# A change to a kernel

A Trainium2 kernel in raw Bass. Each change is traced through the code before it is run; then its result is given, and at the end why.

## The kernel

This version passes the check below. Parts that the changes do not touch are left out, as marked.

~~~python
from contextlib import ExitStack
import numpy as np
import concourse.bass as bass
from concourse import mybir
ALU = mybir.AluOpType
ACT = mybir.ActivationFunctionType
F32 = mybir.dt.float32
BF16 = mybir.dt.bfloat16
U16 = mybir.dt.uint16
U32 = mybir.dt.uint32
AX = mybir.AxisListType
P = 128
NB = 16
T = 128
C = 128
BANK = 512
QB = 4
QT = QB * T
# ... lines 19 to 21 left out
MD = 256
MC = MD // P
DS = 16
DR = 8
XPM = 2 * DS + DR
M_IN = 0
M_XP = M_IN + 2 * MD
M_DT = M_XP + MC * XPM
M_CB = M_DT + MD
M_DB = M_CB + MC
M_NW = M_DB + MC
M_NB = M_NW + 1
# ... lines 34 to 39 left out
def quadratic():
    quad = 1.0 / 3 - 3.0 / 8 * TINY
    root = quad ** 0.5
    shift = (-0.5 + 9.0 / 64 * TINY ** 2) / (2 * root)
    return root, shift, 1.0 - TINY ** 3 / 128 - shift ** 2
# ... lines 45 to 48 left out
    def sb(self, name, shape, dt=F32):
        return self.ctx.enter_context(self.nc.sbuf_tensor(f"{self.tag}_{name}", shape, dt))
# ... lines 51 to 67 left out
def ln_stats(dve, chain, tiles, stats, mv, mv_ready):
    for j, t in enumerate(tiles):
        last = dve.bn_stats(stats[:, j, :], t)
    chain.link(last)
    for j in range(len(tiles)):
        last = dve.bn_aggr(mv[:, j, :], stats[:, j, :])
    last.then_inc(mv_ready, 1)
# ... lines 75 to 79 left out
def ln_apply(dve, srcs, outs, mv, rstd):
    for j, (s, o) in enumerate(zip(srcs, outs)):
        last = dve.tensor_scalar(o, s, mv[:, j, 0:1], rstd[:, j:j + 1], ALU.subtract, ALU.mult)
    return last
class Weights:
    def __init__(self, nc, ctx, tag, w_dram, rows_dram=None):
        self.tag, self.w_dram, self.rows_dram = tag, w_dram, rows_dram
        self.W = ctx.enter_context(nc.sbuf_tensor(tag + "_W", [P, w_dram.shape[1]], F32))
# ... lines 88 to 96 left out
def load_constants(nc, k, x, cst):
    with ExitStack() as ctx:
# ... lines 99 to 101 left out
        with nc.Block() as block:
            @block.sync
            def _(sp):
                sp.dma_start(k["X"][:, :, :], x).then_inc(loaded, 16)
                sp.dma_start(k["ident"][:, :], cst["mats"][:, 0:P]).then_inc(loaded, 16)
# ... lines 107 to 109 left out
            def _(dve):
                dve.memset(k["neghalf"][:, :], -0.5).then_inc(cast, 1)
                dve.memset(k["vertex"][:, :], quadratic()[1]).then_inc(cast, 1)
                dve.memset(k["tiny"][:, :], TINY).then_inc(cast, 1)
                dve.wait_ge(loaded, 64)
                dve.tensor_copy(k["identb"][:, :], k["ident"][:, :]).then_inc(cast, 1)
# ... lines 116 to 118 left out
def mamba_phase(nc, k, w_dram, taps_dram, next_weights):
    R, ident, neghalf = k["R"], k["ident"], k["neghalf"]
    NQ = NB // QB
    NK = MC * DS
    LAG = 3
    PROJECT_AT = LAG + 8
    OUT_AT = LAG + 10
    SLOTS = 4
    STEPS = 2 * MC
    NC = DS // 2
    H_SLOTS = 6
    rows_dram = nc.dram_tensor("m_rows_dram", [2, 2 * DS, QT], F32)
    with ExitStack() as ctx:
# ... lines 132 to 135 left out
        hT = s.sb("hT", [P, QB, T + 3])
        taps = s.sb("taps", [P, MC, 4, P])
        convw = s.sb("convw", [P, MC, 4, P])
        v = s.sb("v", [XPM, QT])
        ab = s.sb("ab", [P, MC, QT])
        rl = s.sb("rl", [P, MC, QT])
        se = s.sb("se", [P, MC, QT])
        small = s.sb("small", [P, MC, QT])
        center = s.sb("center", [P, QB])
        zs = s.sb("zs", [P, 3, MC, QT])
        u = s.sb("u", [P, 3, MC, QT])
        dt = s.sb("dt", [P, 2, MC, QT])
        dtu1 = s.sb("dtu1", [P, 2, QT])
        dBu1 = s.sb("dBu1", [P, 4, QT])
# ... lines 150 to 155 stand in the diff
        stats = s.sb("stats", [P, QB, 6])
        mv = s.sb("mv", [P, QB, 2])
        rstd = s.sb("rstd", [P, QB])
        ps = s.banks()
# ... lines 160 to 170 stand in the diff
        cols = lambda lay, a, n: Wp[:, lay, a:a + n]
        inw = [cols(lay, M_IN, 2 * MD) for lay in range(2)]
        xpw = [cols(lay, M_XP, MC * XPM).rearrange("p (k c) -> p k c", k=MC) for lay in range(2)]
        dtw = [cols(lay, M_DT, MD) for lay in range(2)]
        al = [cols(lay, M_AL, MC * DS).rearrange("p (k c) -> p k c", k=MC) for lay in range(2)]
        outw = Ws[:, M_OUT - M_WP:M_OUT - M_WP + MC * C].rearrange("p (k c) -> p k c", k=MC)
        tokens = lambda t: t.rearrange("p (b t) -> p b t", b=QB)
# ... lines 178 to 191 stand in the diff
            eng.wait_ge(q["a_done"], n)
            return ring_bank(n)
        held = [None]
        layer_slot = lambda j: (j + 1) // NQ % 2
        def ahead_tensor(pe, ar, w, i, j, to, three):
            if w == "turn":
                pe.wait_ge(q["xn_ready"], j + 1)
                bank = ar.fill(pe)
                for b in range(QB):
# ... lines 201 to 207 stand in the diff
                if tap == 0:
                    held[0] = ar.fill(pe)
# ... lines 210 to 249 stand in the diff
                act.activation(se[:, i, :], ab[:, i, :], ACT.Exp, scale=-1.0).then_inc(q["se_ready"], 1)
# ... lines 251 to 258 stand in the diff
                if j >= 1:
                    act.wait_ge(q["dA0_ready"], DS * j)
                    act.wait_ge(q["dA1_ready"], DS * j)
                act.activation(dt[:, to, i, :], se[:, i, :], ACT.Ln, bias=1.0).then_inc(q["log_ready"], 1)
            elif w == "apply":
                act.wait_ge(q["center_ready"], j + 1)
                for b in range(QB):
                    ins = act.activation(xn[:, b, :], R[:, quad * QB + b, :], ACT.Identity, bias=center[:, b:b + 1], scale=rstd[:, b:b + 1])
                ins.then_inc(q["xn_ready"], 1)
        def ahead_pool(pool, w, i, j, to, three):
            if w == "convw":
                pool.wait_ge(q["w_loaded"], 32 * max((j + 1) // NQ, 1))
                by_tap = inw[layer_slot(j)][:, 0:MD].rearrange("p (c e) -> p c e", c=MC).unsqueeze(2)
                pool.tensor_tensor(convw[:, :, :, :], taps[:, :, :, :], bc(by_tap, [P, MC, 4, P]), ALU.mult).then_inc(q["convw_ready"], 1)
            elif w == "rstd":
# ... lines 274 to 280 stand in the diff
            if w == "stats":
                ln_stats(dve, ch, tiles, stats, mv, q["mv_ready"])
            elif w == "center":
                dve.wait_ge(q["rstd_ready"], j + 1)
                dve.wait_ge(q["mv_ready"], j + 1)
                for b in range(QB):
                    ins = dve.tensor_scalar(center[:, b:b + 1], mv[:, b, 0:1], rstd[:, b:b + 1], -1.0, ALU.mult, ALU.mult)
# ... lines 288 to 306 stand in the diff
        in_order = [w for turn in sorted(AHEAD) for w in AHEAD[turn]]
        def decay(act, layer):
            if layer:
                act.wait_ge(q["w_loaded"], 32 * layer)
            count = max(layer, 1)
            act.activation(A[:, layer % 2, :, :], al[layer % 2], ACT.Exp).then_inc(q["exp_neg"], 1)
            act.wait_ge(q["exp_neg"], count)
            act.mul(A[:, layer % 2, :, :], A[:, layer % 2, :, :], -1.0).then_inc(q["A_ready"], 1)
        def load_ahead(sp, layer):
            sp.dma_start(Wp[:, layer % 2, :], w_dram[bass.ds(layer, 1), :, 0:M_WP].rearrange("l p w -> (l p) w")).then_inc(q["w_loaded"], 16)
            sp.dma_start(taps[:, :, :, :], taps_dram[bass.ds(layer, 1), :, :, :].rearrange("l c k e -> (l c) k e").partition_broadcast(P)).then_inc(q["w_loaded"], 16)
        def load_rows(sp, chunk, half):
            pair = 2 * (chunk % (DS // 2))
            src = rows_dram[half, :, :].rearrange("(k n) t -> k n t", k=2)[:, pair:pair + 2, :].rearrange("k n t -> k (n t)")
            sp.dma_start(rows[:, chunk % SLOTS, :, :], src.partition_broadcast(P)).then_inc(rows_in[chunk % SLOTS], 16)
        def rows_there(eng, g):
            chunk = g // STEPS
            if chunk >= 2:
# ... lines 325 to 334 stand in the diff
            END = QUADS * NK
            schedule = {}
            for j in range(ahead):
                for turn in sorted(AHEAD):
# ... lines 339 to 347 stand in the diff
                    def load_late(layer):
                        sp.dma_start(Ws[:, :], w_dram[bass.ds(layer, 1), :, M_WP:M_W].rearrange("l p w -> (l p) w")).then_inc(q["ws_loaded"], 16)
                    load_late(0)
                    for chunk in range(2, QUADS * NC):
                        f, m = divmod(chunk, NC)
# ... lines 353 to 359 stand in the diff
                            sp.wait_ge(q["a_used"], projected(f - 1))
                            load_late(layer)
                        if quad == 1 and m == 0 and layer == ML - 1:
                            next_weights.start(sp)
                        if chunk >= SLOTS:
# ... lines 365 to 371 stand in the diff
                    sp.wait_ge(q["ws_loaded"], 16 * ML)
                @block.vector
                def _(dve):
                    ch = Chain(dve, q["dve_step"])
                    def input_term(g):
                        f, i = divmod(g, NK)
                        if i % STEPS == 0:
                            rows_there(dve, g)
                        if i == 0 and f >= 1:
                            dve.wait_ge(q["dtu0_ready"], f)
                        if g >= MC:
                            dve.wait_ge(q["scan_done"], g - MC + 1)
# ... lines 384 to 390 stand in the diff
                    def output(f, c):
                        if f % NQ == 0 and c == 0:
                            dve.wait_ge(q["ws_loaded"], 16 * (f // NQ + 1))
                        dve.wait_ge(q["acc_done"], NK * (f + 1) - MC + c + 1)
                        dve.scalar_tensor_tensor(ps[:, c, :], u[:, f % 3, c, :], Ws[:, M_D - M_WP + c:M_D - M_WP + c + 1], ps[:, c, :], ALU.mult, ALU.add).then_inc(q["skipped"], 1)
                    def gate(f, c):
                        dve.wait_ge(q["skipped"], MC * f + c + 1)
                        dve.tensor_tensor(y[:, c, :], ps[:, c, :], zs[:, f % 3, c, :], ALU.mult).then_inc(q["y_ready"], 1)
                    input_term(0)
                    for g in range(END + OUT_AT + 1):
                        f, i = g // NK - 1, g % NK
                        if f >= 0 and i == LAG + 1:
                            output(f, 0)
                            output(f, 1)
                            gate(f, 0)
                            gate(f, 1)
                        if f >= 0 and i == OUT_AT:
                            dve.wait_ge(q["a_used"], projected(f) - 1)
                            dve.wait_ge(q["a_done"], projected(f))
                            tiles = R[:, f % NQ * QB:(f % NQ + 1) * QB, :]
                            out = ring_bank(projected(f)).rearrange("p (b c) -> p b c", b=QB)
                            dve.tensor_tensor(tiles, out, tiles, ALU.add).then_inc(q["a_used"], 1)
                        if g + 1 < END and (g + 1) % MC == 0:
                            input_term(g + 1)
                        if g < END:
                            scan(g)
                        for w, i, j in prepared(g):
                            if w == "stats" and j >= NQ - 1:
                                dve.wait_ge(q["a_used"], projected(j + 1 - NQ))
                            ahead_vector(dve, ch, w, i, j, (j + 1) % 2, (j + 1) % 3, (j + 1) % NQ)
                @block.gpsimd
                def _(pool):
                    def input_term(g):
# ... lines 424 to 429 stand in the diff
                            pool.wait_ge(q["scan_done"], g - 4 * MC + 1)
                        pool.tensor_tensor(term_of(g), dtu1[:, f % 2, :], row_of(g, 0), ALU.mult).then_inc(q["dbu1_done"], 1)
                    for g in range(1, 1 + 2 * MC, MC):
                        input_term(g)
                    for g in range(END):
                        pool.wait_ge(q["scan_done"], g + 1)
                        if g % STEPS == 0:
                            rows_there(pool, g)
                        if g >= 6:
                            pool.wait_ge(q["acc_done"], g - 5)
                        pool.tensor_tensor(hc[:, g % 6, :], h[:, g % H_SLOTS, :], row_of(g, 1), ALU.mult).then_inc(q["hc_done"], 1)
                        if g % MC == 0 and g + 5 < END:
                            input_term(g + 5)
                        for w, i, j in prepared(g):
# ... lines 444 to 446 left out
                def _(act):
                    def decays(g):
                        f, i = divmod(g, NK)
                        if f and i == 0 and f % NQ == 0:
                            act.wait_ge(q["A_ready"], f // NQ)
                        if i < MC and f >= 1:
                            act.wait_ge(q["dt_ready"], MC * (f - 1) + i + 1)
# ... lines 454 to 467 stand in the diff
                            ahead_scalar(act, w, i, j, (j + 1) % 2, (j + 1) % 3, (j + 1) % NQ)
                @block.tensor
                def _(pe):
                    ar = Ring(ps, RING_BANKS, q["a_done"], q["a_used"])
                    def summed(g):
                        f, i = divmod(g, NK)
                        pe.wait_ge(q["hc_done"], g + 1)
                        if f >= 1 and i < MC:
                            pe.wait_ge(q["y_ready"], MC * (f - 1) + i + 1)
                        pe.matmul(ps[:, g % MC, :], ident[:, :], hc[:, g % 6, :], start=(i < MC), stop=(i >= NK - MC)).then_inc(q["acc_done"], 1)
                    def project(f):
                        if f % NQ == 0:
                            pe.wait_ge(q["ws_loaded"], 16 * (f // NQ + 1))
                        pe.wait_ge(q["y_ready"], MC * (f + 1))
                        bank = ar.fill(pe)
                        for b in range(QB):
# ... lines 484 to 492 stand in the diff
                            if w == "in" and j % NQ == NQ - 1 and i == 0:
                                pe.wait_ge(q["w_loaded"], 32 * ((j + 1) // NQ))
                            if w == "conv" and j % NQ == NQ - 1 and i == 0:
                                pe.wait_ge(q["convw_ready"], (j + 1) // NQ)
                            ahead_tensor(pe, ar, w, i, j, (j + 1) % 2, (j + 1) % 3)
            s.barrier()
        with nc.Block(no_gpsimd_drain=True) as block:
            @block.sync
# ... lines 501 to 507 stand in the diff
                    load_rows(sp, chunk, 0)
                for slot in range(2):
                    sp.wait_ge(rows_in[slot], 16)
            @block.vector
# ... lines 512 to 522 stand in the diff
            def _(pool):
                for w, i in in_order:
                    ahead_pool(pool, w, i, 0, 0, 0)
            @block.scalar
            def _(act):
                act.wait_ge(q["w_loaded"], 32)
                decay(act, 0)
                for w, i in in_order:
                    ahead_scalar(act, w, i, 0, 0, 0, 0)
            @block.tensor
            def _(pe):
                ar = Ring(ps, RING_BANKS, q["a_done"], q["a_used"])
                pe.wait_ge(q["w_loaded"], 32)
                for w, i in in_order:
                    if w == "conv" and i == 0:
                        pe.wait_ge(q["convw_ready"], 1)
                    ahead_tensor(pe, ar, w, i, 0, 0, 0)
        s.barrier()
        all_layers()
class Ring:
    def __init__(self, ps, banks, done, used):
        self.ps, self.banks, self.done, self.used, self.n = ps, banks, done, used, 0
    def fill(self, pe):
        if self.n >= len(self.banks):
            pe.wait_ge(self.used, self.n - len(self.banks) + 1)
        self.n += 1
        return self.ps[:, self.banks[(self.n - 1) % len(self.banks)], :]
# ... lines 550 to 557 left out
ATT_SEMS = "scores_done scores_used probs_ready pt_done pt_used pv_done o_used".split()
def att_tensor(pe, q, ps, a, H, dh, G, mask, score_banks=(0, 1, 6), others=None, before_scores=None, before_values=None):
    NS = len(score_banks)
    def scores(h):
        bank = ps[:, score_banks[h % NS], :]
# ... lines 563 to 572 left out
    def transposed(h):
# ... lines 574 to 576 left out
        for b in range(QB):
            ins = pe.transpose(ps[:, PT_BANKS[h % 2], b * T:(b + 1) * T], a["prob"][:, h % NPR, b, 0:T], a["ident"][:, :])
        ins.then_inc(q["pt_done"], 1)
    def weighted(h):
        g, slot = h % G, (h // G) % 2
# ... lines 582 to 586 left out
        bank = ps[:, O_BANKS[slot], 0:QB * G * (dh + 1)].rearrange("p (b g d) -> p b g d", b=QB, g=G)
# ... lines 588 to 602 left out
def att_scalar(act, q, ps, a, H, scale, width, others=None):
    def to_sbuf(h):
# ... lines 605 to 607 left out
        act.copy(a["pT"][:, h % 2, :], ps[:, PT_BANKS[h % 2], :]).then_inc(q["pt_used"], 1)
    for h in range(H):
        act.wait_ge(q["scores_used"], h + 1)
        pr = a["prob"][:, h % NPR, :, 0:width]
        act.activation(pr, pr, ACT.Exp, scale=scale).then_inc(q["probs_ready"], 1)
# ... lines 613 to 617 left out
def att_vector(dve, chain, q, ps, a, H, dh, G, null=None, score_banks=(0, 1, 6), others=None):
    NS = len(score_banks)
    def finish(i):
# ... lines 621 to 624 left out
        if null is not None:
            dve.wait_ge(q["null_out"], i + 1)
            chain.link(dve.tensor_tensor(a["otmp"][:, :, :, :], o, null["part"][:, i % 2, :, :].unsqueeze(2), ALU.add))
# ... lines 628 to 630 left out
        dve.tensor_tensor(out, o[:, :, :, 0:dh], bc(a["rec"][:, :, 0:G].unsqueeze(3), [P, QB, G, dh]), ALU.mult).then_inc(q["o_used"], 1)
    done = 0
    for h in range(H):
# ... lines 634 to 648 left out
        dve.tensor_tensor(a["prob"][:, h % NPR, :, 0:T], s, bc(mx.unsqueeze(2), [P, QB, T]), ALU.subtract).then_inc(q["scores_used"], 1)
# ... lines 650 to 661 left out
def attention_phase(nc, k, d, kind):
    X, ident, neghalf = k["X"], k["ident"], k["neghalf"]
    H, dh, G = dict(cross0=(8, 16, 4), causal=(16, 8, 8), cross1=(16, 64, 1))[kind]
    scale = float(dh) ** -0.5
    HD = H * dh
    NC = HD // P
# ... lines 668 to 673 left out
    with ExitStack() as ctx:
# ... lines 675 to 701 left out
        ps = s.banks()
# ... lines 703 to 711 left out
        if kind == "cross1":
            a_ring = lambda: Ring(ps, (6, 7), q["a_done"], q["a_used"])
            hs = BANK // dh
            def schedule(now, before):
# ... lines 716 to 730 left out
                order = [w for h in range(-1, H + 1) for w in work[h] if w[0] != "y"]
# ... lines 732 to 735 left out
        def load_context(sp, quad):
            sp.dma_start(ctq[:, :, :], d["ctx"][:, :, bass.ds(quad * QT, QT)]).then_inc(q["ctx_loaded"], 16)
            if kind == "cross0":
                sp.dma_start(mrow[:, :], d["mask_r"][bass.ds(quad * QT, QT)].partition_broadcast(P)).then_inc(q["ctx_loaded"], 16)
        with nc.Block(no_gpsimd_drain=True) as block:
# ... lines 741 to 754 left out
            def _(dve):
                dve.memset(a["vo"][:, :, :, dh:dh + 1], 1.0).then_inc(q["init"], 1)
                if kind == "cross1":
                    dve.memset(nv[:, dh:dh + 1], 1.0).then_inc(q["init"], 1)
                    dve.memset(kz4[64:128, :, 0, :], 0.0).then_inc(q["init"], 1)
# ... lines 760 to 762 left out
                    dve.tensor_tensor(by_head(qn[:, :]), by_head(wq), bc(nk[:, :].unsqueeze(1), [P, H, dh]), ALU.mult).then_inc(q["dve_step"], 1)
                    dve.wait_ge(q["dve_step"], 1)
                    dve.tensor_reduce(wqn[:, :], by_head(qn[:, :]), AX.X, ALU.add).then_inc(q["init"], 1)
            @block.gpsimd
            def _(pool):
                if kind == "cross1":
                    pool.memset(kz4[0:64, :, 1, :], 0.0).then_inc(q["init"], 1)
        s.barrier()
        def run(quad, now, before, more=False):
            norms = (2 if kind == "cross1" else 1) if before else 0
            if kind == "cross1":
                order, work, at = schedule(now, before)
                null["at"] = lambda h: at[("n", 0)]
            with nc.Block(no_gpsimd_drain=True) as block:
                ahead = [] if before else d["ahead"]
                if KC == 2 and more or ahead:
                    @block.sync
                    def _(sp):
# ... lines 781 to 789 left out
                        else:
                            sp.wait_ge(q["a_used"], max(n for w, n in at.items() if w[0] in "kv"))
# ... lines 792 to 799 left out
                if kind == "cross1":
                    @block.tensor
                    def _(pe):
                        ar = a_ring()
                        def do(w):
# ... lines 805 to 809 left out
                            if w[0] == "y":
                                if ar.n:
                                    pe.wait_ge(q["a_used"], ar.n)
# ... lines 813 to 834 left out
                            ins.then_inc(q["a_done"], 1)
# ... lines 836 to 851 left out
                    def _(act):
                        ar = a_ring()
# ... lines 854 to 877 left out
                else:
                    @block.tensor
                    def _(pe):
                        ar, dr = a_ring(), d_ring()
                        if before:
                            project_out(pe, dr.fill(pe)).then_inc(q["d_done"], 1)
# ... lines 884 to 889 left out
                        ins.then_inc(q["a_done"], 1)
# ... lines 891 to 899 left out
                        pe.matmul(kring.fill(pe), wq, xT[:, :], start=True, stop=True).then_inc(kring.done, 1)
# ... lines 901 to 905 left out
                        ar.drained(pe)
# ... lines 907 to 918 left out
                        ins.then_inc(q["a_done"], 1)
                    if now:
                        @block.scalar
                        def _(act):
                            ar = a_ring()
                            act.copy(xT[:, :], ar.take(act)).then_inc(q["a_used"], 1)
                            if kind == "causal":
                                act.activation(kT[:, :], ar.take(act), ACT.Identity, bias=bk).then_inc(q["a_used"], 1)
                                act.activation(a["qT"][:, 0, :], ar.take(act), ACT.Identity, bias=bq).then_inc(q["a_used"], 1)
                            att_scalar(act, q, ps, a, H, scale, width)
                            act.copy(a["oT"][:, 0, :], ar.take(act)).then_inc(q["a_used"], 1)
                @block.gpsimd
                def _(pool):
                    def norm(j):
                        ln_rstd(pool, QB, mv, rstd, neghalf, 1e-6 if j + 1 < norms else 1e-5, q["mv_ready"], j + 1, q["pool_step"], j + 1, q["rstd_ready"])
                    if kind == "cross1" and now:
                        for h in range(H):
# ... lines 936 to 938 left out
                            pool.tensor_tensor(null["part"][:, h % 2, :, :], bc(a["prob"][:, h % NPR, :, T:T + 1], [P, QB, dh + 1]),
                                               bc(nv[:, :].unsqueeze(1), [P, QB, dh + 1]), ALU.mult).then_inc(q["null_out"], 1)
# ... lines 941 to 946 left out
                def _(dve):
# ... lines 948 to 950 left out
                    last = quad * QB - QB if now else quad * QB
# ... lines 952 to 997 left out
                    if kind != "cross1":
                        def split(h):
                            dve.tensor_scalar(a["kz"][:, h, :], kT[:, :], head(h), None, ALU.mult).then_inc(q["kz_ready"], 1)
# ... lines 1001 to 1031 left out
def join_phase(nc, k, tag, normf_dram=None):
    X, R, neghalf = k["X"], k["R"], k["neghalf"]
    NQ = NB // QB
    own = normf_dram is not None
    first = NQ if own else 0
    with ExitStack() as ctx:
# ... lines 1038 to 1046 left out
        order = ([("S", 0), ("S", 1), ("A", 0), ("S", 2), ("A", 1), ("S", 3), ("A", 2), ("J", 0), ("A", 3)] if own else [("J", 0)])
# ... lines 1048 to 1091 left out
FL, FH, FD, FHID, FHC = 2, 8, 64, 341, 3
# ... lines 1093 to 1098 left out
def local_phase(nc, k, w_dram, rows_dram, rot_dram):
    X, R, ident, neghalf, shift = k["X"], k["R"], k["ident"], k["neghalf"], k["shift"]
    H, dh, HD = FH, FD, FH * FD
    NC = HD // P
    with ExitStack() as ctx:
        s = Scope(nc, ctx, "f")
        W = s.sb("W", [P, F_W])
# ... lines 1106 to 1115 left out
        hT = s.sb("hT", [P, QT])
# ... lines 1117 to 1128 left out
        ps = s.banks()
# ... lines 1130 to 1145 left out
                dve.tensor_copy(R[:, :, :], X[:, :, :]).then_inc(q["init"], 1)
# ... lines 1147 to 1163 left out
        def vector_order(steps):
            order, held = [], []
# ... lines 1166 to 1174 left out
        def run(quad, now, before):
# ... lines 1176 to 1178 left out
            last = quad * QB - QB if now else quad * QB
            kz4 = a["kz"][:, :, :].rearrange("p (c e) t -> p c e t", e=2)
            with nc.Block(no_gpsimd_drain=True) as block:
                @block.tensor
                def _(pe):
                    ar, dr = a_ring(), d_ring()
                    def turn(tile_of):
# ... lines 1186 to 1242 left out
                def _(act):
                    ar = a_ring()
# ... lines 1245 to 1361 left out
                        dve.tensor_tensor(tab[:, 2 * w, :], rot[:, 2 * w, :], sc, ALU.mult).then_inc(q["init"], 1)
                        dve.tensor_tensor(tab[:, 2 * w + 1, 0:half], rot[:, 2 * w + 1, 0:half], sc[:, half:dh], ALU.mult).then_inc(q["init"], 1)
                        dve.tensor_tensor(tab[:, 2 * w + 1, half:dh], rot[:, 2 * w + 1, half:dh], sc[:, 0:half], ALU.mult).then_inc(q["init"], 1)
# ... lines 1365 to 1370 left out
QH = 512
# ... lines 1372 to 1378 left out
def abs_quantile(nc, k, s, tag, a, n, buf, small, ones, ps):
# ... lines 1380 to 1387 left out
    W = 256
# ... lines 1389 to 1495 left out
def quantised_mlp_phase(nc, k, weights, out):
    X, ident, neghalf = k["X"], k["ident"], k["neghalf"]
    N1, N2 = NB * T, QHC * NB * T
    with ExitStack() as ctx:
        s = Scope(nc, ctx, "q")
        W = weights.W
# ... lines 1502 to 1506 left out
        NQ = NB // QB
        xq = s.sb("xq", [P, NQ, QB, C])
        hT = s.sb("hT", [P, NQ, QT])
        hq = s.sb("hq", [P, N1], BF16)
        G = s.sb("G", [P, QHC, N1])
        buf = dict(hi=s.sb("hi", [P, N2], U16), lo=s.sb("lo", [P, N2], U16), junk=s.sb("junk", [P, N2], U16),
                   t=s.sb("t", [P, 2, N1]), m=s.sb("m", [P, 2, N1]))
        small = {x: s.sb(x, [P, 1]) for x in "cand pre total count signs step rank amax inv s unit most".split()}
        small.update(base=s.sb("base", [P, QHC]), lower=s.sb("lower", [P, QHC]), word=s.sb("word", [P, 2], U16),
                     mask=s.sb("mask", [P, 1], mybir.dt.uint32))
# ... lines 1517 to 1525 left out
        ps = s.banks()
# ... lines 1527 to 1553 left out
        with nc.Block(no_gpsimd_drain=True) as block:
# ... lines 1555 to 1579 left out
            def _(act):
                for n in range(NQ):
                    act.wait_ge(q["turned_done"], n + 1)
                    act.activation(hT[:, n, :], ps[:, n, :], ACT.Identity,
                                   bias=W[:, 2 * QH + 1:2 * QH + 2], scale=W[:, 2 * QH:2 * QH + 1]).then_inc(q["hT_ready"], 1)
# ... lines 1585 to 1660 left out
def program(nc, ins, out):
    with ExitStack() as ctx:
        sb = lambda n, shape, dt=F32: ctx.enter_context(nc.sbuf_tensor(n, shape, dt))
        k = dict(
            X=sb("X", [P, NB, C]), R=sb("R", [P, NB, C]), ident=sb("ident", [P, P]), shift=sb("shift", [P, P]),
# ... lines 1666 to 1684 left out
def layouts(i):
# ... lines 1686 to 1702 left out
    xp = i["L0_attn_x_proj_w"].transpose(0, 2, 1)
# ... lines 1704 to 1750 left out
    decay = ((hd + f(0.4 * FD)) / f(1.4 * FD))[None, :] ** power[:, None]
    cos, sin = np.cos(freqs), np.sin(freqs)
    both = lambda lo, hi: np.concatenate([lo, hi], 1)
# ... lines 1754 to 1761 left out
    ins = {n: nc.dram_tensor(f"in_{n}", a.shape, mybir.dt.from_np(a.dtype), kind="ExternalInput").ap() for n, a in arrays.items()}
# ... lines 1763 to 1766 left out
~~~

## The check

Each version is built for the chip and then run in the instruction-level simulator with its race detector on. The run must end, and the outputs must be finite and agree with the reference within bounds. A version can fail by a data race, a semaphore race, a deadlock, NaN or inf, wrong values, a read of memory that it has not written, or a refusal by the build. The simulator fills memory that was never written with NaN and refuses most reads of bytes that still belong to an earlier tile.

## Change 1, to the kernel above

~~~diff
--- before.py
+++ after.py
@@ -150,6 +150,10 @@
         rows = s.sb("rows", [P, SLOTS, 2, 2 * QT])
         A = s.sb("A", [P, 2, MC, DS])
         dA0 = s.sb("dA0", [P, 3, QT])
+        dA1 = s.sb("dA1", [P, 2, QT])
+        BT = s.sb("BT", [P, 2, QB, XPM])
+        dtuT = s.sb("dtuT", [P, QB, P])
+        gT = s.sb("gT", [P, 2, QB, P])
         h = s.sb("h", [P, H_SLOTS, QT])
         hc = s.sb("hc", [P, 6, QT])
         y = s.sb("y", [P, MC, QT])
@@ -160,11 +164,18 @@
         names = ("w_loaded ws_loaded init dve_step exp_neg A_ready pool_step mv_ready rstd_ready xn_ready a_done a_used "
                  "convw_ready staged rows_in0 rows_in1 rows_in2 rows_in3 square_ready abs_ready relu_ready small_ready center_ready se_ready log_ready "
                  "dt_ready dtu0_ready dtu1_ready dbu0_done dbu1_done dA0_ready dA1_ready scan_done hc_done "
-                 "acc_done skipped y_ready ").split()
+                 "acc_done skipped y_ready back_ready back_done ").split()
         q = {n: s.sem(n) for n in names}
         DTU0_BANK, D0_BANK, DECAY1_BANKS = 2, 3, (6, 7)
-        decay_of = lambda g: dA0[:, g // MC % 3, :] if g % MC == 0 else ps[:, DECAY1_BANKS[g // MC % 2], :]
-        term_of = lambda g: ps[:, D0_BANK, :] if g % MC == 0 else dBu1[:, g // MC % 4, :]
+        bank1_of = lambda g: ps[:, DECAY1_BANKS[g // MC % 2], :]
+        def decay_of(g):
+            if g % MC == 0:
+                return dA0[:, g // MC % 3, :]
+            return dA1[:, backs(g) % 2, :] if back_of(g) else bank1_of(g)
+        def term_of(g):
+            if g % MC == 0:
+                return ps[:, D0_BANK, :]
+            return bank1_of(g) if back_of(g) else dBu1[:, g // MC % 4, :]
         row_of = lambda g, which: rows[:, g // STEPS % SLOTS, which, (g // MC % 2) * QT:(g // MC % 2 + 1) * QT]
         rows_in = [q[f"rows_in{slot}"] for slot in range(SLOTS)]
         RING_BANKS = (4, 5)
@@ -178,14 +189,19 @@
         AHEAD = {-14: [("stats", 0), ("rstd", 0)], -9: [("center", 0)], -8: [("apply", 0)], -6: [("turn", 0)],
                  -4: [("convw", 0), ("hT", 0)], -2: [("in", 0)], -1: [("in", 1)], 0: [("zc", 0)], 1: [("zc", 1), ("conv", 0)],
                  2: [("conv", 1)], 3: [("conv", 2), ("conv", 3)], 4: [("conv", 4), ("conv", 5)], 5: [("conv", 6)], 6: [("conv", 7)],
-                 8: [("gate", 0)], 11: [("decay", 0)], 12: [("xp", 0)], 15: [("proj", 0)], 16: [("dtp", 0), ("dtp", 1)], 18: [("soft", 0)],
+                 8: [("gate", 0)], 11: [("decay", 0)], 12: [("xp", 0)], 15: [("proj", 0)], 16: [("bt", 0), ("dtp", 0)], 17: [("btc", 0)], 18: [("dtp", 1), ("soft", 0)],
                  19: [("square", 0)], 20: [("soft", 1)], 21: [("square", 1)], 22: [("log", 0), ("series", 0)], 23: [("log", 1)],
-                 24: [("series", 1), ("pick", 0)], 25: [("add", 0), ("pick", 1)], 26: [("add", 1)], 27: [("dtu", 1)], 30: [("dtu", 0)]}
+                 24: [("series", 1), ("pick", 0)], 25: [("add", 0), ("pick", 1)], 26: [("add", 1)], 27: [("dtu", 1)], 28: [("dtt", 0)], 29: [("dttc", 0)], 30: [("dtu", 0)]}
         GATE = 8
-        OUT_AFTER = 1 + 2 * MC
-        RING = 8
-        def taken(j, n):
-            return RING * j + n + (j if n > OUT_AFTER else max(j - 1, 0))
+        BACK = {3: 3, 6: 5, 8: 12, 11: 14, 14: 25}
+        back_of = lambda g: g % MC == 1 and g % NK // MC in BACK
+        backs = lambda g: sum(1 for e in range(g + 1) if back_of(e))
+        order = {}
+        def numbered(items):
+            for item in items:
+                order[item] = len(order) + 1
+        fills = lambda w, i: w in ("turn", "in", "xp", "bt", "dtp", "dtt") or (w == "conv" and i % 4 == 0)
+        taken = lambda w, i, j: order[w, i, j]
         def ring_bank(n):
             return ps[:, RING_BANKS[(n - 1) % 2], :]
         def given(eng, n):
@@ -201,7 +217,7 @@
                     ins = pe.transpose(bank[:, b * T:(b + 1) * T], xn[:, b, :], ident[:, :])
                 ins.then_inc(q["a_done"], 1)
             elif w == "in":
-                pe.wait_ge(q["a_used"], taken(j, 1))
+                pe.wait_ge(q["a_used"], taken("turn", 0, j))
                 pe.matmul(ar.fill(pe), inw[layer_slot(j)][:, MD + i * P:MD + (i + 1) * P], hT[:, :, 3:], start=True, stop=True).then_inc(q["a_done"], 1)
             elif w == "conv":
                 c, tap = divmod(i, 4)
@@ -210,40 +226,52 @@
                 ins = pe.matmul(held[0], convw[:, c, tap, :], hT[:, :, tap:tap + T], start=(tap == 0), stop=(tap == 3))
                 if tap == 3:
                     ins.then_inc(q["a_done"], 1)
+            elif w == "bt":
+                pe.wait_ge(q["a_used"], taken("xp", 0, j))
+                bank = ar.fill(pe)
+                for b in range(QB):
+                    ins = pe.transpose(bank[:, b * XPM:(b + 1) * XPM], v[:, b * T:(b + 1) * T], ident[0:XPM, 0:XPM])
+                ins.then_inc(q["a_done"], 1)
+            elif w == "dtt":
+                pe.wait_ge(q["dtu1_ready"], j + 1)
+                bank = ar.fill(pe)
+                for b in range(QB):
+                    ins = pe.transpose(bank[:, b * P:(b + 1) * P], dtu1[:, to, b * T:(b + 1) * T], ident[:, :])
+                ins.then_inc(q["a_done"], 1)
             elif w == "xp":
-                pe.wait_ge(q["a_used"], taken(j, 1 + 2 * MC))
+                pe.wait_ge(q["a_used"], taken("conv", 4, j))
                 bank = ar.fill(pe)
                 for c in range(MC):
                     ins = pe.matmul(bank[0:XPM], xpw[layer_slot(j)][:, c, :], u[:, three, c, :], start=(c == 0), stop=(c == MC - 1))
                 ins.then_inc(q["a_done"], 1)
             elif w == "dtp":
-                pe.wait_ge(q["a_used"], taken(j, 6))
+                pe.wait_ge(q["a_used"], taken("xp", 0, j))
                 pe.matmul(ar.fill(pe), dtw[layer_slot(j)][0:XPM, i * P:(i + 1) * P], v[:, :], start=True, stop=True).then_inc(q["a_done"], 1)
         def ahead_scalar(act, w, i, j, to, three, quad):
             if w == "hT":
                 if j >= 1:
                     act.wait_ge(q["dt_ready"], MC * j)
-                act.activation(hT[:, :, 3:], tokens(given(act, taken(j, 1))), ACT.Identity, bias=cols(layer_slot(j), M_NB, 1), scale=cols(layer_slot(j), M_NW, 1)).then_inc(q["a_used"], 1)
+                act.activation(hT[:, :, 3:], tokens(given(act, taken("turn", 0, j))), ACT.Identity, bias=cols(layer_slot(j), M_NB, 1), scale=cols(layer_slot(j), M_NW, 1)).then_inc(q["a_used"], 1)
             elif w == "zc":
                 if j >= 2 and i == 0:
                     act.wait_ge(q["y_ready"], MC * (j - 1))
-                act.copy(zs[:, three, i, :], given(act, taken(j, 2 + i))).then_inc(q["a_used"], 1)
+                act.copy(zs[:, three, i, :], given(act, taken("in", i, j))).then_inc(q["a_used"], 1)
             elif w == "gate":
-                act.wait_ge(q["a_used"], taken(j, 1 + MC))
+                act.wait_ge(q["a_used"], taken("in", 1, j))
                 for c in range(MC):
                     act.activation(zs[:, three, c, :], zs[:, three, c, :], ACT.Silu)
                 for c in range(MC):
-                    act.activation(u[:, three, c, :], given(act, taken(j, 2 + MC + c)), ACT.Silu, bias=cols(layer_slot(j), M_CB + c, 1)).then_inc(q["a_used"], 1)
+                    act.activation(u[:, three, c, :], given(act, taken("conv", 4 * c, j)), ACT.Silu, bias=cols(layer_slot(j), M_CB + c, 1)).then_inc(q["a_used"], 1)
                 act.preload_act_table_set("natural_log_exp_and_others")
             elif w == "proj":
                 if j >= 1:
                     act.wait_ge(q["staged"], 16 * j)
-                act.wait_ge(q["a_used"], taken(j, 6) - 1)
-                act.copy(v[:, :], given(act, taken(j, 6))[0:XPM]).then_inc(q["a_used"], 1)
+                act.wait_ge(q["a_used"], taken("xp", 0, j) - 1)
+                act.copy(v[:, :], given(act, taken("xp", 0, j))[0:XPM]).then_inc(q["a_used"], 1)
             elif w == "soft":
                 if j >= 1:
                     act.wait_ge(q["dt_ready"], MC * j)
-                bank, bias = given(act, taken(j, 7 + i)), cols(layer_slot(j), M_DB + i, 1)
+                bank, bias = given(act, taken("dtp", i, j)), cols(layer_slot(j), M_DB + i, 1)
                 act.activation(ab[:, i, :], bank, ACT.Abs, bias=bias).then_inc(q["abs_ready"], 1)
                 act.activation(rl[:, i, :], bank, ACT.Relu, bias=bias).then_inc(q["relu_ready"], 1)
                 act.wait_ge(q["abs_ready"], MC * j + i + 1)
@@ -251,8 +279,12 @@
             elif w == "square":
                 act.wait_ge(q["se_ready"], MC * j + i + 1)
                 act.wait_ge(q["relu_ready"], MC * j + i + 1)
-                act.activation(ring_bank(taken(j, 7 + i)), se[:, i, :], ACT.Square, scale=quadratic()[0], bias=k["vertex"][:, :]).then_inc(q["square_ready"], 1)
+                act.activation(ring_bank(taken("dtp", i, j)), se[:, i, :], ACT.Square, scale=quadratic()[0], bias=k["vertex"][:, :]).then_inc(q["square_ready"], 1)
                 act.activation(small[:, i, :], se[:, i, :], ACT.Relu, scale=-1.0, bias=k["tiny"][:, :]).then_inc(q["small_ready"], 1)
+            elif w == "btc":
+                act.copy(BT[:, to, :, :], given(act, taken("bt", 0, j))[:, 0:QB * XPM].rearrange("p (b n) -> p b n", b=QB)).then_inc(q["a_used"], 1)
+            elif w == "dttc":
+                act.copy(dtuT[:, :, :], given(act, taken("dtt", 0, j)).rearrange("p (b c) -> p b c", b=QB)).then_inc(q["a_used"], 1)
             elif w == "decay" and j % NQ == NQ - 1:
                 decay(act, (j + 1) // NQ)
             elif w == "log":
@@ -274,7 +306,7 @@
                 ln_rstd(pool, QB, mv, rstd, neghalf, 1e-5, q["mv_ready"], j + 1, q["pool_step"], j + 1, q["rstd_ready"])
             elif w == "dtu" and i == 1:
                 pool.wait_ge(q["dt_ready"], MC * j + MC)
-                pool.wait_ge(q["a_used"], taken(j, 1 + 2 * MC))
+                pool.wait_ge(q["a_used"], taken("conv", 4, j))
                 pool.tensor_tensor(dtu1[:, to, :], dt[:, to, 1, :], u[:, three, 1, :], ALU.mult).then_inc(q["dtu1_ready"], 1)
         def ahead_vector(dve, ch, w, i, j, to, three, quad, first=False):
             tiles = [R[:, quad * QB + b, :] for b in range(QB)]
@@ -288,19 +320,19 @@
                 ins.then_inc(q["center_ready"], 1)
             elif w == "series":
                 dve.wait_ge(q["square_ready"], MC * j + i + 1)
-                bank = ring_bank(taken(j, 7 + i))
+                bank = ring_bank(taken("dtp", i, j))
                 ch.link(dve.scalar_tensor_tensor(bank, bank, quadratic()[2], se[:, i, :], ALU.add, ALU.mult))
             elif w == "pick":
                 dve.wait_ge(q["log_ready"], MC * j + i + 1)
                 dve.wait_ge(q["small_ready"], MC * j + i + 1)
-                dve.copy_predicated(dt[:, to, i, :], small[:, i, :].bitcast(U32), ring_bank(taken(j, 7 + i))).then_inc(q["a_used"], 1)
+                dve.copy_predicated(dt[:, to, i, :], small[:, i, :].bitcast(U32), ring_bank(taken("dtp", i, j))).then_inc(q["a_used"], 1)
             elif w == "add":
-                dve.wait_ge(q["a_used"], taken(j, 7 + i))
+                dve.wait_ge(q["a_used"], taken("dtp", i, j))
                 dve.wait_ge(q["relu_ready"], MC * j + i + 1)
                 dve.tensor_tensor(dt[:, to, i, :], dt[:, to, i, :], rl[:, i, :], ALU.add).then_inc(q["dt_ready"], 1)
             elif w == "dtu" and i == 0:
                 dve.wait_ge(q["dt_ready"], MC * j + 1)
-                dve.wait_ge(q["a_used"], taken(j, 1 + 2 * MC))
+                dve.wait_ge(q["a_used"], taken("conv", 4, j))
                 if not first:
                     dve.wait_ge(q["dbu0_done"], DS * (j + 1))
                 dve.tensor_tensor(ps[:, DTU0_BANK, :], dt[:, to, 0, :], u[:, three, 0, :], ALU.mult).then_inc(q["dtu0_ready"], 1)
@@ -325,10 +357,12 @@
                 eng.wait_ge(rows_in[chunk % SLOTS], 16 * (chunk // SLOTS + (chunk % SLOTS >= 2)))
         def rows_free(sp, chunk):
             sp.wait_ge(q["dbu0_done"], DS // NC * (chunk - SLOTS + 1))
-            sp.wait_ge(q["dbu1_done"], DS // NC * (chunk - SLOTS + 1))
+            last = STEPS * (chunk - SLOTS + 1)
+            sp.wait_ge(q["dbu1_done"], last // MC - backs(last - 1))
             sp.wait_ge(q["hc_done"], STEPS * (chunk - SLOTS + 1))
         def stage_rows(sp, half):
             sp.dma_start(rows_dram[half, :, :], v[0:2 * DS, :]).then_inc(q["staged"], 16)
+        numbered([(w, i, 0) for w, i in in_order if fills(w, i)])
         def all_layers():
             QUADS = ML * NQ
             ahead = QUADS - 1
@@ -339,9 +373,12 @@
                     at = turn if j or turn > GATE else (turn - min(AHEAD)) * (GATE + 2) // (GATE - min(AHEAD))
                     schedule.setdefault(NK * j + at, []).extend((w, i, j) for w, i in AHEAD[turn])
             prepared = lambda g: schedule.get(g, [])
-            def projected(f):
-                j = f + 1
-                return taken(j, OUT_AFTER) + 1 if j < ahead else RING * ahead + j
+            order.clear()
+            for g in range(END + PROJECT_AT + 1):
+                if g >= NK and g % NK == PROJECT_AT:
+                    numbered([("project", 0, g // NK - 1)])
+                numbered([item for item in prepared(g) if fills(*item[0:2])])
+            projected = lambda f: taken("project", 0, f)
             with nc.Block(no_gpsimd_drain=True) as block:
                 @block.sync
                 def _(sp):
@@ -353,7 +390,7 @@
                         layer, quad = divmod(f, NQ)
                         if quad == 1 and m == 1 and layer < ML - 1:
                             if layer:
-                                sp.wait_ge(q["a_used"], taken(layer * NQ - 2, RING))
+                                sp.wait_ge(q["a_used"], taken("dtp", 1, layer * NQ - 2))
                                 sp.wait_ge(q["convw_ready"], layer)
                             load_ahead(sp, layer + 1)
                         if quad == 0 and m == 7 and layer:
@@ -365,7 +402,7 @@
                             rows_free(sp, chunk)
                         load_rows(sp, chunk, f % 2)
                         if m == NC - 1 and f < ahead:
-                            sp.wait_ge(q["a_used"], taken(f, 6))
+                            sp.wait_ge(q["a_used"], taken("xp", 0, f))
                             stage_rows(sp, (f + 1) % 2)
                             sp.wait_ge(q["staged"], 16 * (f + 1))
                     next_weights.wait(sp)
@@ -384,7 +421,12 @@
                         dve.tensor_tensor(term_of(g), ps[:, DTU0_BANK, :], row_of(g, 0), ALU.mult).then_inc(q["dbu0_done"], 1)
                     def scan(g):
                         dve.wait_ge(q["dA0_ready" if g % MC == 0 else "dA1_ready"], g // MC + 1)
-                        dve.wait_ge(q["dbu0_done" if g % MC == 0 else "dbu1_done"], g // MC + 1)
+                        if back_of(g):
+                            dve.wait_ge(q["back_done"], backs(g))
+                        elif g % MC == 0:
+                            dve.wait_ge(q["dbu0_done"], g // MC + 1)
+                        else:
+                            dve.wait_ge(q["dbu1_done"], g // MC + 1 - backs(g))
                         if g >= H_SLOTS:
                             dve.wait_ge(q["hc_done"], g - H_SLOTS + 1)
                         dve.tensor_tensor_scan(h[:, g % H_SLOTS, :], decay_of(g), term_of(g), 0.0, ALU.mult, ALU.add).then_inc(q["scan_done"], 1)
@@ -424,6 +466,8 @@
                         f, i = divmod(g, NK)
                         if i % STEPS == 1:
                             rows_there(pool, g)
+                        if back_of(g):
+                            return
                         if i == 1 and f >= 1:
                             pool.wait_ge(q["dtu1_ready"], f)
                         if g // MC >= 4:
@@ -454,14 +498,27 @@
                         behind = 3 * MC if g % MC == 0 else 2 * MC
                         if g >= behind:
                             act.wait_ge(q["scan_done"], g - behind + 1)
+                        if g >= behind and back_of(g - behind) and g % MC:
+                            act.mul(tokens(bank1_of(g))[:, :, 0:1], ident[:, 0:QB].unsqueeze(2), 0.0)
                         act.activation(tokens(decay_of(g))[:, :, 1:T], tokens(dt[:, f % 2, g % MC, :])[:, :, 1:T],
                                        ACT.Exp, scale=A[:, f // NQ % 2, g % MC, i // MC:i // MC + 1]).then_inc(q["dA0_ready" if g % MC == 0 else "dA1_ready"], 1)
+                    def scaled(g):
+                        f, n = g // NK, g % NK // MC
+                        slot = backs(g) % 2
+                        if backs(g) > 2:
+                            act.wait_ge(q["back_done"], backs(g) - 2)
+                        for b in range(QB):
+                            ins = act.activation(gT[:, slot, b, :], dtuT[:, b, :], ACT.Copy, scale=BT[:, f % 2, b, n:n + 1])
+                        ins.then_inc(q["back_ready"], 1)
                     for g in range(3):
                         decays(g)
                     for g in range(END):
                         ready = g + 4 if g % MC == 0 else g + 2
                         if ready < END:
                             decays(ready)
+                        for n, turn in BACK.items():
+                            if g % NK == turn:
+                                scaled(g - turn + MC * n + 1)
                         for w, i, j in prepared(g):
                             if w == "hT" and j % NQ == NQ - 1:
                                 act.wait_ge(q["w_loaded"], 32 * ((j + 1) // NQ))
@@ -484,9 +541,17 @@
                             for c in range(MC):
                                 ins = pe.matmul(bank[:, b * C:(b + 1) * C], y[:, c, b * T:(b + 1) * T], outw[:, c, :], start=(c == 0), stop=(c == MC - 1))
                         ins.then_inc(q["a_done"], 1)
+                    def turned_back(g):
+                        pe.wait_ge(q["back_ready"], backs(g))
+                        pe.wait_ge(q["scan_done"], g - 2 * MC + 1)
+                        for b in range(QB):
+                            ins = pe.transpose(bank1_of(g)[:, b * T:(b + 1) * T], gT[:, backs(g) % 2, b, :], ident[:, :])
+                        ins.then_inc(q["back_done"], 1)
                     for g in range(END + PROJECT_AT + 1):
                         if g >= NK and g % NK == PROJECT_AT:
                             project(g // NK - 1)
+                        if g + 1 < END and back_of(g + 1):
+                            turned_back(g + 1)
                         if LAG <= g < END + LAG:
                             summed(g - LAG)
                         for w, i, j in prepared(g):
@@ -501,7 +566,7 @@
             def _(sp):
                 load_ahead(sp, 0)
                 sp.wait_ge(q["w_loaded"], 32)
-                sp.wait_ge(q["a_used"], taken(0, 6))
+                sp.wait_ge(q["a_used"], taken("xp", 0, 0))
                 stage_rows(sp, 0)
                 sp.wait_ge(q["staged"], 16)
                 for chunk in range(2):
@@ -512,11 +577,12 @@
             def _(dve):
                 dve.memset(hT[:, :, 0:3], 0.0).then_inc(q["init"], 1)
                 dve.memset(dA0[:, :, :].rearrange("p s (b t) -> p s b t", b=QB)[:, :, :, 0:1], 0.0).then_inc(q["init"], 1)
+                dve.memset(dA1[:, :, :].rearrange("p s (b t) -> p s b t", b=QB)[:, :, :, 0:1], 0.0).then_inc(q["init"], 1)
                 for bank in DECAY1_BANKS:
                     dve.memset(tokens(ps[:, bank, :])[:, :, 0:1], 0.0).then_inc(q["init"], 1)
                 dve.wait_ge(q["w_loaded"], 32)
                 ch = Chain(dve, q["dve_step"])
-                dve.wait_ge(q["init"], 4)
+                dve.wait_ge(q["init"], 5)
                 for w, i in in_order:
                     ahead_vector(dve, ch, w, i, 0, 0, 0, 0, first=True)
             @block.gpsimd
~~~

### Trace

1. The hunks, in order.
   - Allocation: new SBUF `dA1` [P,2,512], `BT` [P,2,4,40], `dtuT` [P,4,128], `gT` [P,2,4,128].
   - Names: semaphores `back_ready` and `back_done`. `decay_of`/`term_of` switch places for back steps: decay in `dA1`, term in PSUM bank 6 or 7.
   - `AHEAD`: adds `bt`, `btc`, `dtt`, `dttc` and moves `dtp 1` to turn 18. `BACK` and a counted `order` replace the arithmetic `taken`.
   - `ahead_tensor`: `bt` and `dtt` transposes into ring banks 4/5. `ahead_scalar`: their copies out, plus renamed `taken` calls. `ahead_pool` and `ahead_vector`: renamed calls.
   - `rows_free`, `load_late` and `stage_rows`: new counts. `all_layers` renumbers `order`.
   - `scan`: waits `back_done` on back steps. Pool `input_term`: returns on back steps.
   - `decays`: an added `act.mul` on bank 6/7. `scaled` writes `gT`. `turned_back` on PE writes bank 6/7.
   - Prologue: memset of `dA1` column 0, `init` 5.

2. Constants: MC=2, DS=16, NK=32, QB=4, QT=512. A back step has odd `g` and n = `g % NK // MC` in {3,6,8,11,14}, so i = 7, 13, 17, 23, 29. `bank1_of` uses `g // MC % 2`: n=3 gives bank 7, n=6 bank 6, n=8 bank 6, n=11 bank 7, n=14 bank 6. NK/MC is 16, so parity is the same in every block.

3. Is the ring numbering the PE issue order? PE does `project`, `turned_back`, `summed`, then prepared items; `order` numbers `project` first, then prepared fills, at each g. `turned_back` and `summed` use no ring bank. The numbering agrees. With xp as number n, the steady order is xp n, bt n+1, dtp0 n+2, dtp1 n+3, next turn n+4, dtt n+5, in0 n+6, in1 n+7.

4. Can the `a_used` increments arrive out of order? btc (n+1) is ACT at turn 17, before soft0, whose results lead to pick0 (n+2) on DVE through `log_ready`. pick1 (n+3) precedes hT (n+4), because hT waits `dt_ready` for `MC * j`, which needs add1, which waits `taken("dtp", 1, ...)`. dttc (n+5) follows hT on ACT. The order holds.

5. Do the new fills deadlock? dtt at PE step 28 needs `dtu1_ready`, made by Pool at step 27 after `scan_done` 28. Scan 27 needs no PE work later than the step-22 `turned_back`. dtt's ring wait is pick1, DVE step 25. in1 at step 31 needs dttc, ACT step 29. In the prologue dtp1 waits for btc, which precedes soft on ACT. No cycle appears.

6. Are `BT` and `dtuT` written before `scaled` reads them? The prologue writes `BT[:, 0]` and `dtuT` for f=0; later `to` is (j+1)%2 and the reader uses f%2 with f=j+1. For an ACT read after an ACT write, zc1 at turn 1 waits for in1, whose fill waits for dttc. In the last block there is no in1, but `decays(37)`, relative to the previous block, waits for scan 33, which needs the decay issued at ACT step 31, after dttc. ScalarE is strict FIFO, so dttc is finished. That closes it.

7. Are the values right? `bt` turns v [40,128] into [128,40] per b, 160 columns, within one bank. `gT` = `dtuT` times B_n per token, and turning it back gives dtu·B for channel chunk 1. Column n of `BT` is row n of v, which `row_of(g, 0)` also takes. `ACT.Copy` with a pointer scale reads SBUF, as ACTIVATE allows. `gT` slots are guarded by `back_done >= backs - 2`.

8. Do the counters without back steps agree? `scan` on a normal odd g waits `dbu1_done >= g // MC + 1 - backs(g)`; Pool skips exactly the back steps. Example: g=9, 4+1-1 = 4 terms (n=0,1,2,4). Correct. `rows_free` subtracts `backs(last - 1)` likewise. `init` is 1+1+1+2 = 5.

9. Now `decays` and bank column 0. The added line is `if g >= behind and back_of(g - behind) and g % MC:` followed by `act.mul(tokens(bank1_of(g))[:, :, 0:1], ident[:, 0:QB].unsqueeze(2), 0.0)`. For odd g, behind is 4. At g=11 the earlier user was g=7 (n=3), so column 0 of bank 7 is zeroed, after `scan_done >= 8`, and the decay follows in the same bank. That trip is sound.

10. What of a step that is itself back and whose predecessor in the bank was back? BACK holds both 6 and 8. At g=17, `back_of(13)` is true and `back_of(17)` is true. The condition has no test of `back_of(g)`, so the `act.mul` writes zeros into column 0 of each of four token groups in bank 6. For g=17 `decay_of` is `dA1`, and bank 6 is where PE puts the term.

11. Is that `act.mul` ordered against PE's `turned_back(17)`? ACT issues it in `decays(17)` at step 15 (`ready = g + 2`), after `act.wait_ge(q["scan_done"], 14)`. PE issues the transposes at step 16 after `back_ready >= 3` and `pe.wait_ge(q["scan_done"], g - 2 * MC + 1)`, also 14. The third `back_ready` comes from `scaled` at ACT turn 12, three steps before the `act.mul`. So `back_ready` does not cover it.

12. Could another PE wait cover it? Before `turned_back(17)`, PE's `summed` calls, the last being g=12 at step 15, wait on `hc_done >= 13`, from Pool after scan 12. xp at step 12 waits on conv4's use, from the gate at ACT step 8 (10 for the compressed first quad). bt, which waits for `proj` at ACT step 15, comes after `turned_back` at step 16. `dA1_ready` from decays(17) is waited for by DVE `scan(17)`, not by PE. Nothing orders the two writers in either direction.

13. Consequence: both are released by the same increment, scan 13. PE's transpose over columns 0..511 and ACT's write of columns 0, 128, 256, 384 touch the same bytes of bank 6 in all partitions. The Trainium skill on PSUM states that a TensorE write and a ScalarE write in one bank and quadrant at once raise `PSUM_COLLISION`. If the zeros land last, the first token's term is also lost, a wrong-value result behind the race. This occurs in the first block and every later one.

14. The other places: n=8's next user is n=10, not back; n=11's is n=13, not back; n=14's is n=0 of the next block, not back. n=3's is n=5. Only the pair 6, 8 is exposed. SBUF growth is 4096+1280+2048+4096 = 11520 bytes per partition; the full total cannot be formed, as weight widths are left out.

15. Weighing: the ring, counters, staging and values close. The unordered pair at g=17, ACT's zeroing against PE's transpose on bank 6, is present whatever the timing and is met in the first block. The forecast is a data race, ahead of any wrong values.

Verdict before the run: it fails with a data race (chance of passing: 5 in 100).

### Result

The version failed with a data race.

~~~text
PsumBankConflict: PSUM bank conflict (core 0): PE WRITE(m_ps) and the earlier Activation WRITE(m_ps) both use PSUM bank 6, partitions 0-31, and nothing orders them: the earlier instruction is Activation instruction #75 and engine PE is only synchronized with Activation instructions through #68.
Prior Instruction I-6629 : ACT Activation wait:S[m_scan_done]>=14 out=[dt.float32@m_ps_set+3072:[[4096, 128], [128, 4]]] in=[dt.float32@ident_set:[[128, 128], [1, 4]], 0, 0, 0] func=ActivationFunctionType.Identity 
Current Instruction I-8984 :  PE Matmult wait:S[m_scan_done]>=14 out=[dt.float32@m_ps_set+3072:[[4096, 128], [1, 128]]] in=[dt.float32@ident_set:[[128, 128], [1, 128]], dt.float32@m_gT_set+512:[[1024, 128], [1, 128]]] start_tensor_calc=True stop_tensor_calc=True is_transpose=True tile_size=(128, 128) tile_position=(0, 0) 
~~~

## Trying a fix

Steps 10 to 12 found it: at g=17 the `act.mul` and `turned_back(17)` both wait for `m_scan_done` 14 and write `m_ps_set+3072`, bank 6. The PE line's `m_gT_set+512` is slot 1, `backs(17)` being 3. The zeroing must skip back steps.

~~~diff
--- before.py
+++ after.py
@@ -499,5 +499,5 @@
                         if g >= behind:
                             act.wait_ge(q["scan_done"], g - behind + 1)
-                        if g >= behind and back_of(g - behind) and g % MC:
+                        if g >= behind and back_of(g - behind) and not back_of(g) and g % MC:
                             act.mul(tokens(bank1_of(g))[:, :, 0:1], ident[:, 0:QB].unsqueeze(2), 0.0)
                         act.activation(tokens(decay_of(g))[:, :, 1:T], tokens(dt[:, f % 2, g % MC, :])[:, :, 1:T],
~~~

At g=17 ScalarE now writes only `dA1`, so PE alone fills bank 6. Column 0 is zeroed at g=21, whose predecessor is back, after scan 17 and hence after `back_done`. At the other back steps the predecessor decay is closed by its scan. No count or allocation changes. The remaining risk is a second fault behind the first, in the new ring order or the left-out lines, but the printed waits appear to close. Chance of passing: 85 in 100.

The patched version passed the check.

The passing run confirms that the two writers of bank 6 were the only fault the check finds; the patched version was not run on a chip. The patch cures the fault: it removes a write that the transposes would overwrite, adds no wait, and gives up neither an overlap nor a part of the change. With the printed `BACK`, only the pair 6 and 8 meets the new test, so no other place needs mending.

## Why change 1 failed

The deciding rule comes from the message and the Trainium skill's PSUM page: two engines may not touch one bank and quadrant unordered. The page says that the chip raises `PSUM_COLLISION` when they meet, and that a colliding ScalarE write is mostly dropped, so a chip is at risk too. Before the change PE never wrote banks 6 and 7 in this phase: the prologue zeroed column 0 once, `decays` wrote only `1:T`, and `scan_done` ordered those writes after the scan's reads.

The trace in hindsight. The forecast was right. Steps 10 to 12 decided it, and they hold: two back steps in a row share a bank, both writers are released by one count, and no other PE wait covers the `act.mul`. Step 1's list names `load_late` where the edited wait is the one before `load_ahead`; the count for `load_late` changes only through `projected`, and nothing rests on it.

The patched version passes with the ring numbering, the new fills and the `dtuT` and `BT` order of steps 3 to 8 unchanged, which settles those for the simulator only. Step 13's lost terms are a consequence of the same race, not a second fault, and the patched version lacks that write.

To carry over. When some steps hand a PSUM bank from one engine to another and a clean-up write restores it afterwards, check consecutive users of the same bank that are both special. The clean-up must be skipped there or ordered before the new writer; ordered after it, the clean-up would destroy the new data.
